# A change to a kernel

A Trainium2 kernel in raw Bass. Each change is traced through the code before it is run; then its result is given, and at the end why.

## The inputs

The reference program's inputs, by name, type and shape:

~~~text
L0_attn_a_x: float32 [4, 512, 128]
L0_attn_a_q_w: float32 [16, 64, 128]
L0_attn_a_q_b: float32 [16, 1, 64]
L0_attn_a_k_w: float32 [16, 64, 128]
L0_attn_a_k_b: float32 [16, 1, 64]
L0_attn_a_v_w: float32 [16, 64, 128]
L0_attn_a_v_b: float32 [16, 1, 64]
L0_attn_a_l_w: float32 [128, 1024]
L0_attn_a_l_b: float32 [1, 128]
L0_attn_b_w_attn: float32 [384, 128]
L0_attn_b_w_proj: float32 [128, 128]
L0_ffn_Wr: float32 [128, 16]
L0_ffn_Wg: float32 [16, 128, 64]
L0_ffn_Wu: float32 [16, 128, 64]
L0_ffn_Wd: float32 [16, 64, 128]
L0_ffn_Sg: float32 [128, 128]
L0_ffn_Su: float32 [128, 128]
L0_ffn_Sd: float32 [128, 128]
L1_attn_a_slope_rate: float32 [8, 1, 1]
L1_attn_a_qkvu_w: float32 [512, 128]
L1_attn_a_qkvu_b: float32 [512]
L1_attn_a_out_w: float32 [128, 128]
L1_attn_a_out_b: float32 [128]
L1_attn_a_theta: float32 [8, 1, 16]
L1_attn_b_w_norm_in: float32 [128]
L1_attn_b_w_norm_out: float32 [128]
L1_attn_b_router_w1: float32 [128, 64]
L1_attn_b_router_w2: float32 [64, 3]
L1_attn_b_router_b2: float32 [3]
L1_attn_b_ttt_w1: float32 [128, 32]
L1_attn_b_ttt_b1: float32 [32]
L1_attn_b_ttt_w2: float32 [32, 32]
L1_attn_b_ttt_b2: float32 [32]
L1_attn_b_lambdas: float32 [8]
L1_attn_b_slr_wq1: float32 [128, 32]
L1_attn_b_slr_wq2: float32 [128, 32]
L1_attn_b_slr_wk1: float32 [128, 32]
L1_attn_b_slr_wk2: float32 [128, 32]
L1_attn_b_slr_wv: float32 [128, 32]
L1_attn_b_slr_wo: float32 [32, 128]
L1_attn_b_slr_lam: float32 []
L1_attn_b_landmarks: float32 [64, 128]
L1_attn_b_mix_w: float32 [256, 128]
L1_attn_b_bus_compress: float32 [128, 128]
L1_attn_b_bus_expand: float32 [128, 128]
L1_attn_b_bus_publish: float32 [128, 128]
L1_ffn_W1: float32 [512, 128]
L1_ffn_b1: float32 [512]
L1_ffn_W2: float32 [128, 512]
L1_ffn_b2: float32 [128]
L2_attn_a_Wq: float32 [128, 128]
L2_attn_a_bq: float32 [128]
L2_attn_a_Wk: float32 [128, 128]
L2_attn_a_bk: float32 [128]
L2_attn_a_Wv: float32 [128, 128]
L2_attn_a_bv: float32 [128]
L2_attn_a_Wo: float32 [128, 128]
L2_attn_a_bo: float32 [128]
L2_attn_a_beta: float32 [1]
L2_attn_b_in_proj_w: float32 [512, 128]
L2_attn_b_conv_w: float32 [256, 4]
L2_attn_b_conv_b: float32 [256]
L2_attn_b_x_proj_w: float32 [96, 256]
L2_attn_b_dt_proj_w: float32 [256, 64]
L2_attn_b_dt_proj_b: float32 [256]
L2_attn_b_A_log: float32 [256, 16]
L2_attn_b_D: float32 [256]
L2_attn_b_out_proj_w: float32 [128, 256]
L2_ffn_gate_w: float32 [8, 128]
L2_ffn_gate_b: float32 [8]
L2_ffn_w1: float32 [8, 128, 176]
L2_ffn_b1: float32 [8, 176]
L2_ffn_w3: float32 [8, 128, 176]
L2_ffn_b3: float32 [8, 176]
L2_ffn_w2: float32 [8, 176, 128]
L2_ffn_b2: float32 [8, 128]
L2_ffn_sw1: float32 [128, 176]
L2_ffn_sb1: float32 [176]
L2_ffn_sw3: float32 [128, 176]
L2_ffn_sb3: float32 [176]
L2_ffn_sw2: float32 [176, 128]
L2_ffn_sb2: float32 [128]
L3_attn_a_qkv_w: float32 [128, 384]
L3_attn_a_qkv_b: float32 [384]
L3_attn_a_out_w: float32 [128, 128]
L3_attn_a_out_b: float32 [128]
L3_attn_b_in_proj_w: float32 [128, 512]
L3_attn_b_conv_w: float32 [256, 1, 4]
L3_attn_b_conv_b: float32 [256]
L3_attn_b_x_proj_w: float32 [256, 96]
L3_attn_b_dt_proj_w: float32 [64, 256]
L3_attn_b_dt_proj_b: float32 [256]
L3_attn_b_A_log: float32 [256, 16]
L3_attn_b_D_param: float32 [256]
L3_attn_b_out_proj_w: float32 [256, 128]
L3_ffn_wf: float32 [128, 128]
L3_ffn_uf: float32 [128, 128]
L3_ffn_bf: float32 [128]
L3_ffn_wi: float32 [128, 128]
L3_ffn_ui: float32 [128, 128]
L3_ffn_bi: float32 [128]
L3_ffn_wc: float32 [128, 128]
L3_ffn_uc: float32 [128, 128]
L3_ffn_bc: float32 [128]
L3_ffn_wo: float32 [128, 128]
L3_ffn_uo: float32 [128, 128]
L3_ffn_bo: float32 [128]
L3_ffn_in_c: float32 [128]
~~~

## The kernel

This version passes the check below. Parts that the changes do not touch are left out, as marked.

~~~python
from contextlib import ExitStack
import numpy as np
import concourse.bass as bass
from concourse import mybir
F32 = mybir.dt.float32
BF16 = mybir.dt.bfloat16
ALU = mybir.AluOpType
ACT = mybir.ActivationFunctionType
AX = mybir.AxisListType
B, S, D = 4, 512, 128
P = 128
TT = S // P
# ... lines 13 to 17 left out
        self.sem, self.per = sem, per
    def at(self, b, k):
        return b * self.per + k
class Layer:
    def __init__(self, nc, name, core, groups, **signals):
        self.nc, self.name, self.core = nc, name, core
# ... lines 24 to 34 left out
    def sb(self, key, shape, dt=F32):
        return self.ctx.enter_context(self.nc.sbuf_tensor(f"{self.name}_{key}", shape, dt))
    def ps(self, key, shape, dt=F32):
        return self.ctx.enter_context(self.nc.psum_tensor(f"{self.name}_{key}", shape, dt))
    def close(self):
        self.ctx.close()
        self.core.spent = self.sems
# ... lines 42 to 52 left out
    def w(self, group, name, lo=0, hi=None):
        at, rows, width = self.columns[group][name]
        hi = width if hi is None else hi
        return self.weights[group][0:rows, at + lo:at + hi]
    def all_rows(self, group, name):
        at, _, width = self.columns[group][name]
# ... lines 59 to 64 left out
    L = Layer(nc, name, core, [],
              centred=B,
              square=B,
              kept=B,
              var=B,
              eps=B,
# ... lines 71 to 83 left out
            def _(pe):
                for step in range(B + 3):
                    if step < B:
                        pe.matmul(banks[:, step, :], core.w("const", "centre"), core.x[:, step * S:(step + 1) * S],
                                  start=True, stop=True).then_inc(L["centred"].sem, 1)
                    b = step - 1
                    if 0 <= b < B:
                        pe.wait_ge(L["square"].sem, L["square"].at(0, b + 1))
                        for t in range(TT):
                            mm = pe.matmul(ps_var[:, b, t:t + 1], square[:, b, t * P:(t + 1) * P],
                                           core.w("const", "mean", 0, 1), start=True, stop=True)
                        mm.then_inc(L["var"].sem, 1)
                    b = step - 3
                    if b >= 0:
                        pe.wait_ge(L["diag"].sem, L["diag"].at(0, b + 1))
                        pe.wait_ge(L["kept"].sem, L["kept"].at(0, b + 1))
                        pe.matmul(banks[:, b, :], core.w("const", "ones"), diag[:, b, :, :], start=True, stop=True)\
                            .then_inc(L["spread"].sem, 1)
            @block.scalar
            def _(act):
                for b in range(B):
                    act.wait_ge(L["centred"].sem, L["centred"].at(0, b + 1))
                    act.activation(square[:, b, :], banks[:, b, :], ACT.Square).then_inc(L["square"].sem, 1)
# ... lines 107 to 127 left out
                        dve.wait_ge(L["spread"].sem, L["spread"].at(0, b + 1))
# ... lines 129 to 131 left out
            def _(pool):
                for b in range(B):
                    pool.wait_ge(L["eps"].sem, L["eps"].at(0, b + 1))
                    pool.tensor_tensor(small[:, 1, b, :], small[:, 0, b, :], core.w("const", "minus_half", 0, TT), ALU.pow)\
                        .then_inc(L["rstd"].sem, 1)
# ... lines 137 to 142 left out
        self.L, self.banks, self.steps, self.last = L, banks, steps, last
# ... lines 144 to 161 left out
        L, n = self.L, b - self.first
# ... lines 163 to 194 left out
        pool.tensor_tensor(self.small[:, 1, :], self.small[:, 0, :], self.L.core.w("const", "minus_half", 0, TT), ALU.pow)\
# ... lines 196 to 200 left out
        dve.tensor_tensor(self.diag_sb[:, :, :], self.L.core.w("const", "eye").unsqueeze(1).to_broadcast([P, TT, P]),
                          self.small[:, 1, :].unsqueeze(2).to_broadcast([P, TT, P]), ALU.mult)\
# ... lines 203 to 215 left out
HEADS, HD = 16, 64
def query_softmax_attention(nc, core, name, inner):
    PAIRS = HEADS // 2
# ... lines 219 to 221 left out
    L = Layer(nc, name, core, ["mha"], **NextNorm.SIGNALS,
              v_ps=2 * TT * B, v_sb=2 * TT * B, qk_ps=2 * GROUPS, qk_sb=2 * GROUPS,
              scores=STEPS, top=STEPS, shift=STEPS, probs=2 * STEPS, inverse=STEPS, vs=STEPS,
              ctx_ps=STEPS, ctx_sb=GROUPS, joined=GROUPS, done=GROUPS)
    with L.ctx:
        w = lambda n, lo, hi: core.w("mha", n, lo, hi)
        scale = float(HD) ** -0.5
# ... lines 229 to 389 left out
            def _(act):
                bias_qk(act, 0)
                exps(act, 0)
                exps(act, 1)
                bias_qk(act, 1)
                for p in range(SLOTS):
                    g, odd = divmod(p, 2)
                    if p + 1 < SLOTS:
                        exps(act, 2 * p + 2)
                        exps(act, 2 * p + 3)
                    if odd and g + 2 < GROUPS:
                        bias_qk(act, g + 2)
                    if finished(p, 3) is not None:
                        nx.square(act, finished(p, 3))
                if inner == B:
                    nx.square(act, B - 1)
# ... lines 406 to 444 left out
            def _(pool):
                for p in range(SLOTS):
                    scale_v(pool, 2 * p)
                    scale_v(pool, 2 * p + 1)
                    if finished(p, 5) is not None:
                        nx.rstd(pool, finished(p, 5))
                if inner == B:
                    nx.rstd(pool, B - 1)
# ... lines 453 to 455 left out
def routed_ffn(nc, core, name, group, E, routed, shared, gated, inner, last_in):
    NT = routed + shared
    N = B * NT
    PARTS = 3 * E
    NTOK = B * TT
    L = Layer(nc, name, core, [group], **NextNorm.SIGNALS, **NextNorm.LAST,
              logits=1, route=23, expd=1, turned=1, parts_in=1, weights=B, weights_in=B,
              up=N, first=N, product=N, silu=N, spread=B * routed, hidden=B * routed, down=N, added=B, cast=4, done=B)
    with L.ctx:
# ... lines 465 to 470 left out
        parts_wide = L.sb("parts", [P, NTOK, P], BF16)
        parts = parts_wide[:, :, 0:PARTS].rearrange("p t (a e) -> p t a e", e=E)
# ... lines 473 to 530 left out
                .then_inc(L["spread"].sem, 1)
# ... lines 532 to 585 left out
            dve.wait_ge(L["spread"].sem, L["spread"].at(0, routed_before(n) + 1))
# ... lines 587 to 698 left out
            def _(act):
                if last_in:
                    late.square(act, B - 1)
                for n in range(END):
                    if n < N:
                        factor(act, n)
                        if gated and n:
                            silu(act, n - 1)
                    elif gated and n == N:
                        silu(act, N - 1)
                    if n == 4:
                        act.wait_ge(L["route"].sem, L["route"].at(0, 2))
                        act.activation(e[:, :, :], e[:, :, :], ACT.Exp).then_inc(L["expd"].sem, 1)
                    if n == 11:
                        take_parts(act)
                    if gated and 12 <= n < 12 + B:
                        take_weights(act, n - 12)
                    if normed(n, 2) is not None:
                        nx.square(act, normed(n, 2))
                if inner == B:
                    nx.square(act, B - 1)
# ... lines 720 to 767 left out
            def _(pool):
                pool.tensor_copy(eye16[:, :], eye).then_inc(L["cast"].sem, 1)
                pool.memset(parts_wide[:, :, :], 0.0).then_inc(L["cast"].sem, 1)
                if last_in:
                    late.rstd(pool, B - 1)
                pool.memset(cw_rows[:, :], 0.0).then_inc(L["cast"].sem, 1)
                pool.tensor_copy(pick16[:, :], core.all_rows(group, "pick")).then_inc(L["cast"].sem, 1)
                for b in range(inner):
                    nx.rstd(pool, b)
    L.close()
KH, KHD = 16, 8
KJ, KG = 4, 4
# ... lines 780 to 790 left out
def keep_attention(nc, core, name, inner, last_in):
    ROUNDS = DROPPED // 8
    PAIRS = B * KJ * TT
    SLOTS = B * KT * TT
    L = Layer(nc, name, core, ["keep", "bitffn"], **NextNorm.SIGNALS, **NextNorm.LAST, eye16=1, later16=1, blank=3, rowsum=2, total=1, gamma=2, scaled=2, rounded=2, clipped=2, ones_first=1, ones_rows=2 * B - 1, v_one=1,
              front=2 * B, high=2 * B, rest=2 * B, mid=2 * B, low=2 * B, loaded=16 * 24 * B,
              s1=B * SPB, top1=B * SPB, exp1=B * KJ * 16, fold1=B * KJ, sum1=B * KJ * 2, total1=B * KJ * 2, inv1=B * KJ * TT, hits=B * KJ * TT,
              choice=2 * ROUNDS + 13, masked0=64, masked1=64, masked2=64, masked3=64,
              s2=SLOTS, top2=SLOTS, lower=4 * B * KT, rows=B * KT, q2=B * KT,
              st=2 * SLOTS, exp2=2 * SLOTS, av=PAIRS, c_sb=B * KJ, c_turn=B * KJ, c_inv=B * KJ, c_out=B * KJ,
              pv=B, v=B, o_turn=B, o_sb=B, projected=B, done=B)
    with L.ctx:
        w = lambda n, *a: core.w("keep", n, *a)
        scale = float(KHD) ** -0.5
        eye = core.w("const", "eye")
        eye16, later16 = L.sb("eye16", [P, P], BF16), L.sb("later16", [P, P], BF16)
        parts = L.sb("parts", [P, 2, 3, S], BF16)
# ... lines 808 to 816 left out
        low = L.sb("low", [P, 2, TT, P], BF16)
# ... lines 818 to 829 left out
        probs1, at = {}, 0
# ... lines 831 to 857 left out
                .then_inc(L["front"].sem, 1)
        def high_part(act, b, i):
            n = 2 * b + i
            act.wait_ge(L["front"].sem, L["front"].at(0, n + 1))
# ... lines 862 to 868 left out
                dve.wait_ge(L["low"].sem, L["low"].at(0, n - 1))
# ... lines 870 to 881 left out
                .then_inc(L["low"].sem, 1)
# ... lines 883 to 909 left out
            sync.wait_ge(L["low"].sem, L["low"].at(0, n + 1))
# ... lines 911 to 1024 left out
            dve.tensor_tensor_scan(cum, core.w("const", "ones_s", 0, OLD), eq, 0.0, ALU.mult, ALU.add)\
# ... lines 1026 to 1350 left out
                            pool.tensor_copy(stack[:, b, i, :, :].bitcast(F32), core.w("const", ("q_ones", "k_ones")[i])
                                             .unsqueeze(2).to_broadcast([P, KT, S // 2]))\
# ... lines 1353 to 1369 left out
            def _(sync):
                for b in range(B):
                    for i in range(2):
                        if b or i == 0:
                            load_stacks(sync, b, i)
                load_masks(sync)
    L.close()
LH, LHD = 8, 16
FG = 2
HG = LH // FG
LROWS = 32
def linear_attention(nc, core, name, inner, last_in):
    L = Layer(nc, name, core, ["light"], **NextNorm.SIGNALS, **NextNorm.LAST, masks=LH, growth=1, blank=2, angle=16, table=FG,
              proj=4 * B, feats=4 * B, rot=4 * B, pv=B, v=B, vpad=B, v_late=B, vw=B, pu=B, u=B,
              kturn=FG * B, ktok=FG * B, states=B, state=B,
              energy=FG * B, masked=LH * B, mixed=B, square=B, gated=B,
              var=B, eps=B, rstd=B, diag=B, spread=B, scaled=B, projected=B, done=B)
    with L.ctx:
# ... lines 1388 to 1398 left out
        state = L.sb("state", [P, 2, FG, TT, HG * LHD])
# ... lines 1400 to 1402 left out
        front = L.ps("front", [P, 2, S])
# ... lines 1404 to 1424 left out
                    pe.wait_ge(L["state"].sem, L["state"].at(0, b))
# ... lines 1426 to 1468 left out
            pe.wait_ge(L["state"].sem, L["state"].at(0, b + 1))
# ... lines 1470 to 1494 left out
                .then_inc(L["spread"].sem, 1)
# ... lines 1496 to 1526 left out
            dve.tensor_scalar(t0, core.w("const", "token"), w("theta", j, j + 1), None, ALU.mult)\
# ... lines 1528 to 1571 left out
                .then_inc(L["state"].sem, 1)
# ... lines 1573 to 1583 left out
            dve.wait_ge(L["spread"].sem, L["spread"].at(0, b))
# ... lines 1585 to 1587 left out
            dve.wait_ge(L["spread"].sem, L["spread"].at(0, b + 1))
# ... lines 1589 to 1720 left out
                        pool.tensor_tensor(sums[:, 1, :], sums[:, 0, :], core.w("const", "minus_half", 0, TT), ALU.pow)\
# ... lines 1722 to 1749 left out
    L = Layer(nc, name, core, ["bitffn"], **NextNorm.SIGNALS, **NextNorm.LAST, up=N, hidden=N, down=N, done=B)
# ... lines 1751 to 1777 left out
            def _(pe):
                if last_in:
                    late.centre(pe, B - 1)
                for n in range(END):
                    if n < N:
                        widen(pe, n)
                    if 0 <= n - 2 < N:
                        narrow(pe, n - 2)
                    if n == 2 and last_in:
                        late.var(pe, B - 1)
                    if n == 5 and last_in:
                        late.spread(pe, B - 1)
                    if normed(n, 3) is not None:
                        if last_in:
                            pe.wait_ge(L["in_xn"].sem, L["in_xn"].at(0, 1))
                        nx.centre(pe, normed(n, 3))
                    if normed(n, 5) is not None:
                        nx.var(pe, normed(n, 5))
                    if normed(n, 7) is not None:
                        nx.spread(pe, normed(n, 7))
            @block.scalar
            def _(act):
                if last_in:
                    late.square(act, B - 1)
                for n in range(END):
                    if n < N:
                        m = n % FT
                        act.wait_ge(L["up"].sem, L["up"].at(0, n + 1))
                        act.wait_ge(L["down"].sem, L["down"].at(0, max(n - 2, 0)))
                        act.activation(h[:, n % 3, :], up[:, n % 3, :], ACT.Relu, bias=b1[:, m:m + 1])\
                            .then_inc(L["hidden"].sem, 1)
                    if normed(n, 4) is not None:
                        nx.square(act, normed(n, 4))
            @block.vector
            def _(dve):
                if last_in:
                    late.keep(dve, B - 1)
                    late.eps(dve, B - 1)
                    late.diag(dve, B - 1)
                    late.scale(dve, B - 1)
                for n in range(END):
                    if normed(n, 2) is not None or n == N + 2 and inner < B:
                        b = (n - 2) // FT - 1
                        x = core.x[:, b * S:(b + 1) * S]
                        dve.wait_ge(L["down"].sem, L["down"].at(0, FT * (b + 1)))
                        dve.scalar_tensor_tensor(out=x, in0=out[:, b % 2, :], scalar=b2, in1=x, op0=ALU.add,
                                                 op1=ALU.add).then_inc(L["done"].sem, 1)
                    if normed(n, 8) is not None:
                        nx.scale(dve, normed(n, 8))
                    if normed(n, 4) is not None:
                        nx.keep(dve, normed(n, 4))
                    if normed(n, 6) is not None:
                        nx.eps(dve, normed(n, 6))
                        nx.diag(dve, normed(n, 6))
            @block.gpsimd
            def _(pool):
                if last_in:
                    late.rstd(pool, B - 1)
                for b in range(inner):
                    nx.rstd(pool, b)
# ... lines 1838 to 1841 left out
def landmark_layer(nc, core, name, inner, last_in):
    NU = B * TT
    L = Layer(nc, name, core, ["slr"], **NextNorm.SIGNALS, **NextNorm.LAST, lam=2, chain=3, chain_sb=3,
              sq=B, var=B, eps=B, rstd=B, diag=B, spread=B, xl=B, drive=B, ema=B, wide_q=B,
              q=B, q_sb=B, k=B, k_sb=B, v_ps=B, v_sb=B,
              hid=1, hid_sb=2, lscore=1, arc=8, lexp=1, wide=3, logit=1, router=7, rexp=1,
              scores=NU, highest=NU, top=NU, probs=2 * NU, ratio=2 * NU, mixp=NU, turn=NU, turn_sb=NU,
              averaged=B, inv=B, ctx=B, ctx_turn=B, ctx_sb=B, slr=B, joined=2 * B, mix=B, sq_out=B, mix_sb=B,
              var_out=B, eps_out=B, rstd_out=B, diag_out=B, spread_out=B, scaled=B, result=B, bus=B, bus_sb=B,
              done=B)
    with L.ctx:
# ... lines 1853 to 1877 left out
        drive = (joined, mix)
# ... lines 1879 to 2080 left out
        def scan(dve, b):
            dve.wait_ge(L["drive"].sem, L["drive"].at(0, b + 1))
            dve.tensor_tensor_scan(ema[:, b, :], lam_row[:, :], drive[b % 2][:, :], 0.0, ALU.mult, ALU.add)\
                .then_inc(L["ema"].sem, 1)
# ... lines 2085 to 2089 left out
        def widen(dve):
# ... lines 2091 to 2095 left out
            dve.tensor_tensor(wide[:, :, :], hid[:, 0, :].unsqueeze(2).to_broadcast([64, B, P]),
                              hid[:, 1, :].unsqueeze(2).to_broadcast([64, B, P]), ALU.mult).then_inc(L["wide"].sem, 1)
# ... lines 2098 to 2193 left out
        with nc.Block() as block:
# ... lines 2195 to 2306 left out
            def _(dve):
                dve.tensor_copy(lam_row[:, :], w("lam").to_broadcast([P, S])).then_inc(L["lam"].sem, 1)
# ... lines 2309 to 2378 left out
            def _(pool):
# ... lines 2380 to 2383 left out
                def widen_last(b):
                    pool.wait_ge(L["xl"].sem, L["xl"].at(0, b + 1))
                    pool.tensor_copy(qwide[:, b, :], xl[:, b, S - 1:S].to_broadcast([P, P])).then_inc(L["wide_q"].sem, 1)
# ... lines 2387 to 2407 left out
def pair_attention(nc, core, name, inner, last_in):
# ... lines 2409 to 2411 left out
    with L.ctx:
# ... lines 2413 to 2509 left out
        with nc.Block() as block:
# ... lines 2511 to 2534 left out
            def _(act):
                act.activation(col[:, 0, 2:3], w("beta"), ACT.Exp).then_inc(L["expb"].sem, 1)
                if last_in:
                    late.square(act, B - 1)
                for a in range(B + 2):
                    o = a - 1
                    if is_batch(a):
                        soften(act, a, k, "k", ps_k, "soft_k", 1)
                        take_v(act, a)
                        soften(act, a, q, "q", ps_q, "soft_q", 0)
                    if normed(o):
                        nx.square(act, o)
# ... lines 2547 to 2594 left out
            def _(pool):
                if last_in:
                    late.rstd(pool, B - 1)
                for b in range(inner):
                    nx.rstd(pool, b)
    L.close()
def cell(nc, core, name, last_in):
    L = Layer(nc, name, core, ["cell"], **NextNorm.LAST, start=1, gates=3 * B, opened=3 * B, kept=B, new=B, state=B,
              first=B, answer=B, answered=B, done=B)
    with L.ctx:
# ... lines 2605 to 2607 left out
        ps = L.ps("ps", [P, 2, 3, S])
        out = L.ps("out", [P, 2, S])
# ... lines 2610 to 2612 left out
        def from_input(pe, b):
# ... lines 2614 to 2617 left out
            for j, m in enumerate(("wf", "wi", "wc")):
                pe.matmul(ps[:, b % 2, j, :], w(m), xn(b), start=True, stop=False)
        def from_state(pe, b):
            pe.wait_ge(L["start"].sem, L["start"].at(0, 1))
            pe.wait_ge(L["state"].sem, L["state"].at(0, b))
            for j, m in enumerate(("uf", "ui", "uc")):
                pe.matmul(ps[:, b % 2, j, :], w(m), c[:, :], start=False, stop=True).then_inc(L["gates"].sem, 1)
# ... lines 2625 to 2629 left out
        def answer_state(pe, b):
            pe.wait_ge(L["state"].sem, L["state"].at(0, B))
            pe.matmul(out[:, b % 2, :], w("uo"), c[:, :], start=False, stop=True).then_inc(L["answer"].sem, 1)
        with nc.Block() as block:
# ... lines 2634 to 2657 left out
            def _(act):
                if last_in:
                    late.square(act, B - 1)
                for b in range(B):
                    for j, (to, fn, bias) in enumerate(((f, ACT.Sigmoid, "bf"), (i_, ACT.Sigmoid, "bi"),
                                                        (n_, ACT.Tanh, "bc"))):
                        act.wait_ge(L["gates"].sem, L["gates"].at(0, 3 * b + j + 1))
                        if j == 0:
                            act.wait_ge(L["kept"].sem, L["kept"].at(0, b))
                        if j == 1:
                            act.wait_ge(L["new"].sem, L["new"].at(0, b))
                        act.activation(to[:, :], ps[:, b % 2, j, :], fn, bias=w(bias)).then_inc(L["opened"].sem, 1)
                for b in range(B):
                    act.wait_ge(L["answer"].sem, L["answer"].at(0, b + 1))
                    act.wait_ge(L["done"].sem, L["done"].at(0, max(b - 1, 0)))
                    if b == 0:
                        act.wait_ge(L["state"].sem, L["state"].at(0, B))
                    act.activation(h[:, b % 2, :], out[:, b % 2, :], ACT.Tanh, bias=w("bo"))\
                        .then_inc(L["answered"].sem, 1)
            @block.vector
            def _(dve):
                dve.tensor_copy(c[:, :], w("in_c").to_broadcast([P, S])).then_inc(L["start"].sem, 1)
# ... lines 2680 to 2682 left out
                for b in range(B):
                    dve.wait_ge(L["opened"].sem, L["opened"].at(0, 3 * b + 1))
                    dve.wait_ge(L["start"].sem, L["start"].at(0, 1))
                    dve.wait_ge(L["state"].sem, L["state"].at(0, b))
# ... lines 2687 to 2691 left out
                    dve.tensor_tensor(c[:, :], ig[:, :], h[:, 0, :], ALU.add).then_inc(L["state"].sem, 1)
# ... lines 2693 to 2700 left out
            def _(pool):
                if last_in:
                    late.rstd(pool, B - 1)
    L.close()
DI, NS, CONV, RANK = 256, 16, 4, 64
CT = DI // P
def state_space(nc, core, name, g, inner, last_in):
    PAIRS = B * NS
    RING = 3
    L = Layer(nc, name, core, [g], **NextNorm.SIGNALS, **NextNorm.LAST, consts=1, a_exp=1, a_neg=1, taps=CT,
              skip_diag=CT,
# ... lines 2712 to 2719 stand in the diff
        w = lambda n, *at: core.w(g, n, *at)
        w_taps = L.sb("w_taps", [P, CONV, DI])
        skip_diag = L.sb("skip_diag", [P, CT, P])
        zs, delta = (L.sb(n, [P, 2, CT, S]) for n in ("zs", "delta"))
        u, du = (L.sb(n, [P, CT, S]) for n in ("u", "du"))
        low = L.sb("low", [P, S])
        rest = low[R:2 * R, :]
# ... lines 2727 to 2751 stand in the diff
                pe.wait_ge(L["soft_pos"].sem, L["soft_pos"].at(b, CT))
            if b == 1 and t == 0 and last_in:
# ... lines 2754 to 2762 left out
        def project_x(pe, b, t, taps):
            if taps[0] == 0 and b == 1 and t == 0:
                pe.wait_ge(L["soft_abs"].sem, L["soft_abs"].at(0, CT))
                pe.wait_ge(L["soft_pos"].sem, L["soft_pos"].at(0, CT))
# ... lines 2767 to 2772 left out
            ps = x_bank(b, t)
            for back in taps:
                mm = pe.matmul(ps[:, back:], w_taps[:, CONV - 1 - back, t * P:(t + 1) * P],
# ... lines 2776 to 2779 left out
        def project_low(pe, b):
# ... lines 2781 to 2784 left out
            mm.then_inc(L["low"].sem, 1)
        def project_delta(pe, b, t):
            pe.wait_ge(L["low_sb"].sem, L["low_sb"].at(b, 1))
            if b and t:
                pe.wait_ge(L["soft_abs"].sem, L["soft_abs"].at(b, t))
                pe.wait_ge(L["soft_pos"].sem, L["soft_pos"].at(b, t))
            pe.matmul(pre_bank(b, t), core.all_rows(g, "w_dt")[P - RANK:, t * P:(t + 1) * P], low[P - RANK:, :],
                      start=True, stop=True).then_inc(L["pre"].sem, 1)
        def project_out(pe, b):
            pe.wait_ge(L["gated"].sem, L["gated"].at(b, CT))
            if b + 2 < B:
                pe.wait_ge(L["soft_abs"].sem, L["soft_abs"].at(b + 2, CT))
                pe.wait_ge(L["soft_pos"].sem, L["soft_pos"].at(b + 2, CT))
            if b == B - 2:
                pe.wait_ge(L["nx_xn"].sem, L["nx_xn"].at(0, 1))
            if b == B - 1:
                pe.wait_ge(L["nx_xn"].sem, L["nx_xn"].at(0, B - 1))
# ... lines 2802 to 2822 stand in the diff
                pe.wait_ge(L["gated"].sem, L["gated"].at(b - 1, t + 1))
            else:
                pe.wait_ge(L["skip_diag"].sem, L["skip_diag"].at(0, t + 1))
            pe.matmul(py[:, t, :], skip_diag[:, t, :], u[:, t, :], start=True, stop=False, skip_group_check=True)
        def add_up(pe, k):
            pe.wait_ge(L["read"].sem, L["read"].at(0, k + 1))
            for t in range(CT):
                mm = pe.matmul(py[:, t, :], eye, read[:, k % 2, t, :], start=False, stop=k % NS == NS - 1,
                               skip_group_check=True)
            mm.then_inc(L["summed"].sem, 1)
        def between(pe, b, n):
            if b + 1 < B:
# ... lines 2835 to 2839 left out
                    project_delta(pe, b + 1, (n - 7) // 2)
                if n == 11 and b:
# ... lines 2842 to 2847 stand in the diff
                    if n == 13:
                        late.spread(pe, B - 1)
# ... lines 2850 to 2874 left out
        def raw_z(act, b, t):
# ... lines 2876 to 2878 left out
            act.activation(zs[:, b % 2, t, :], front[:, :], ACT.Copy).then_inc(L["zraw"].sem, 1)
        def raw_x(act, b):
            act.wait_ge(L["xps"].sem, L["xps"].at(b, 1))
            act.wait_ge(L["du"].sem, L["du"].at(b - 1, CT))
            act.wait_ge(L["summed"].sem, L["summed"].at(b - 1, 1))
            act.activation(u[:, 0, :], front[:, :], ACT.Identity, bias=w("conv_b", 0, 1)).then_inc(L["xraw"].sem, 1)
        def silu_z(act, b, t):
            if b:
                act.wait_ge(L["zraw"].sem, L["zraw"].at(b - 1, t + 1))
                act.activation(zs[:, b % 2, t, :], zs[:, b % 2, t, :], ACT.Silu).then_inc(L["zs"].sem, 1)
            else:
                act.wait_ge(L["zps"].sem, L["zps"].at(0, t + 1))
                act.activation(zs[:, 0, t, :], z_bank(0, t), ACT.Silu).then_inc(L["zs"].sem, 1)
        def silu_x(act, b, t):
            act.wait_ge(L["xps"].sem, L["xps"].at(b, t + 1))
            if b:
                act.wait_ge(L["du"].sem, L["du"].at(b - 1, CT))
                act.wait_ge(L["summed"].sem, L["summed"].at(b - 1, 1))
# ... lines 2897 to 2901 left out
        def magnitude(act, b, t):
            act.wait_ge(L["pre"].sem, L["pre"].at(b, t + 1))
            if b >= 2:
                act.wait_ge(L["decay"].sem, L["decay"].at(b - 1, 0))
            act.activation(delta[:, b % 2, t, :], pre_bank(b, t), ACT.Abs, bias=w("dt_b", t, t + 1))\
                .then_inc(L["soft_abs"].sem, 1)
        def positive_part(act, b, t):
            act.wait_ge(L["pre"].sem, L["pre"].at(b, t + 1))
            if b:
                act.wait_ge(L["delta"].sem, L["delta"].at(b - 1, t + 1))
            act.activation(positive[:, t, :], pre_bank(b, t), ACT.Relu, bias=w("dt_b", t, t + 1))\
                .then_inc(L["soft_pos"].sem, 1)
        def soft_exp(act, b, t):
            act.wait_ge(L["soft_abs"].sem, L["soft_abs"].at(b, t + 1))
            act.activation(delta[:, b % 2, t, :], delta[:, b % 2, t, :], ACT.Exp, scale=-1.0)\
                .then_inc(L["soft_exp"].sem, 1)
        def soft_log(act, b, t):
            act.wait_ge(L["soft_exp"].sem, L["soft_exp"].at(b, t + 1))
            act.activation(delta[:, b % 2, t, :], delta[:, b % 2, t, :], ACT.Ln, bias=1.0)\
                .then_inc(L["soft_log"].sem, 1)
        def copy_low(act, b):
            act.wait_ge(L["low"].sem, L["low"].at(b, 1))
# ... lines 2924 to 2950 stand in the diff
            dve.wait_ge(L["split"].sem, L["split"].at(b, 1))
            dve.tensor_tensor(rest[:, :], low[0:R, :], hi, ALU.subtract).then_inc(L["split"].sem, 1)
            dve.wait_ge(L["split"].sem, L["split"].at(b, 2))
            dve.tensor_copy(to[R:2 * R, :], rest[:, :]).then_inc(L["split"].sem, 1)
            dve.tensor_copy(mid[:, :], rest[:, :]).then_inc(L["split"].sem, 1)
            dve.wait_ge(L["split"].sem, L["split"].at(b, 4))
            dve.tensor_tensor(to[2 * R:3 * R, :], rest[:, :], mid[:, :], ALU.subtract).then_inc(L["split"].sem, 1)
        def add_positive(dve, b, t):
            dve.wait_ge(L["soft_log"].sem, L["soft_log"].at(b, t + 1))
# ... lines 2960 to 2975 stand in the diff
            dve.tensor_tensor(read[:, k % 2, :, :], state[:, k % 2, :, :],
                              pc[:, :].unsqueeze(1).to_broadcast([P, CT, S]), ALU.mult).then_inc(L["read"].sem, 1)
        def gate(dve, b):
            for t in range(CT):
                dve.wait_ge(L["summed"].sem, L["summed"].at(b, NS))
                dve.wait_ge(L["zs"].sem, L["zs"].at(b, t + 1))
                if b:
                    dve.wait_ge(L["projected"].sem, L["projected"].at(b - 1, 1))
                dve.tensor_tensor(y[:, t, :], py[:, t, :], zs[:, b % 2, t, :], ALU.mult).then_inc(L["gated"].sem, 1)
# ... lines 2985 to 2987 left out
        with nc.Block() as block:
            @block.tensor
            def _(pe):
# ... lines 2991 to 2994 left out
                    project_z(pe, 0, t)
                project_low(pe, 0)
# ... lines 2997 to 3006 stand in the diff
                    b, n = divmod(k, NS)
                    if k + 1 < PAIRS:
                        spread_c(pe, k + 1)
                    if b and n == 0:
# ... lines 3011 to 3018 stand in the diff
                    nx.centre(pe, B - 1)
                    nx.var(pe, B - 1)
                    nx.spread(pe, B - 1)
            @block.scalar
            def _(act):
# ... lines 3024 to 3029 left out
                    magnitude(act, 0, t)
                for t in range(CT):
# ... lines 3032 to 3047 stand in the diff
                    if ahead:
                        if n == 3:
# ... lines 3050 to 3074 left out
            def _(dve):
                for t in range(CT):
                    dve.tensor_tensor(w_taps[:, :, t * P:(t + 1) * P],
                                      w("w_in", t * P, (t + 1) * P).unsqueeze(1).to_broadcast([P, CONV, P]),
# ... lines 3079 to 3082 left out
                        .then_inc(L["skip_diag"].sem, 1)
                split_parts(dve, 0)
                for t in range(CT):
# ... lines 3086 to 3091 stand in the diff
                    add_positive(dve, 0, t)
                dve.wait_ge(L["delta"].sem, L["delta"].at(0, CT))
                dve.wait_ge(L["u"].sem, L["u"].at(0, CT))
# ... lines 3095 to 3102 stand in the diff
                        gate(dve, b - 1)
                    if b + 1 < B:
                        if n == 8:
# ... lines 3106 to 3142 left out
                read_out(dve, PAIRS - 1)
# ... lines 3144 to 3147 left out
                if inner == B:
                    nx.keep(dve, B - 1)
# ... lines 3150 to 3159 stand in the diff
                        for t in range(CT if b else 1):
                            pool.wait_ge(L["delta"].sem, L["delta"].at(b, t + 1))
                            pool.wait_ge(L["u"].sem, L["u"].at(b, t + 1))
                            pool.wait_ge(L["drive"].sem, L["drive"].at(b, 0))
# ... lines 3164 to 3174 stand in the diff
                    if b == B - 1 and n in (6, 12):
                        nx.rstd(pool, n // 6 - 1)
# ... lines 3177 to 3183 left out
VARIANTS = 4
def elu_attention(nc, core, name, inner, last_in):
    L = Layer(nc, name, core, ["elu"], **NextNorm.SIGNALS, **NextNorm.LAST, blank=3,
              pq=B, pk=B, relu=2 * B, expo=2 * B, feats=2 * B, variant=B, pv=B, v=B, kturn=B, ktok=B,
              states=B, state=(TT - 1) * B, energy=VARIANTS * B, masked=4 * VARIANTS * B, mixed=VARIANTS * B,
              c_sb=VARIANTS * B, c_turn=VARIANTS * B, norm=2 * VARIANTS * B, outs=VARIANTS * B,
              turned=B, outs_sb=B, projected=B, done=B)
    with L.ctx:
# ... lines 3192 to 3197 left out
        state = L.sb("state", [P, 2, TT - 1, VARIANTS, P])
# ... lines 3199 to 3202 left out
        front = L.ps("front", [P, 2, S])
        heads = L.ps("heads", [P, 4, S])
        pmix, last = L.ps("mix", [P, S]), L.ps("last", [P, S])
# ... lines 3206 to 3211 left out
        def project_q(pe, b):
            if b == B - 1 and last_in:
                pe.wait_ge(L["in_xn"].sem, L["in_xn"].at(0, 1))
            if b:
                pe.wait_ge(L["state"].sem, L["state"].at(0, (TT - 1) * b))
# ... lines 3217 to 3253 left out
        def mix(pe, b, j):
            n = VARIANTS * b + j
            if j == 0:
                pe.wait_ge(L["state"].sem, L["state"].at(0, (TT - 1) * (b + 1)))
            pe.wait_ge(L["masked"].sem, L["masked"].at(0, 4 * (n + 1)))
            pe.wait_ge(L["c_sb"].sem, L["c_sb"].at(0, n))
            for t in range(1, TT):
                pe.matmul(pmix[:, tok(t)], state[:, b % 2, t - 1, j, :], feats[:, b % 2, 0, tok(t)],
# ... lines 3262 to 3297 left out
        def expand(act, b, i):
# ... lines 3299 to 3304 left out
            act.activation(expo[:, i, :], front[:, i, :], ACT.Exp, bias=w(bias)).then_inc(L["expo"].sem, 1)
        def take_keys(act, b):
            act.wait_ge(L["kturn"].sem, L["kturn"].at(0, b + 1))
            act.wait_ge(L["states"].sem, L["states"].at(0, b))
            act.activation(ktok[:, :, :], front[:, 1, :].rearrange("p (t c) -> p t c", t=TT), ACT.Copy)\
                .then_inc(L["ktok"].sem, 1)
        def take_mix(act, b, j):
# ... lines 3312 to 3314 left out
            act.activation(c_sb[:, :], pmix[:, :], ACT.Copy).then_inc(L["c_sb"].sem, 1)
        def take_outs(act, b):
            act.wait_ge(L["turned"].sem, L["turned"].at(0, b + 1))
            act.wait_ge(L["projected"].sem, L["projected"].at(0, b))
            act.activation(outs_t[:, :], front[:, 1, :], ACT.Copy).then_inc(L["outs_sb"].sem, 1)
# ... lines 3320 to 3336 left out
        def take_states(dve, b):
            by_head = lambda m: m.rearrange("p (r j e) -> p r j e", r=4, j=VARIANTS)
            for t in range(1, TT):
# ... lines 3340 to 3343 left out
                dve.tensor_tensor(state[:, b % 2, t - 1, :, :].rearrange("p j (r w) -> p r j w", r=4)[:, :, :, 0:EW],
                                  by_head(front[:, 0, at:at + EH * EW]), by_head(core.w("const", "block16")),
                                  ALU.mult).then_inc(L["state"].sem, 1)
        def mask(dve, b, j):
            n = VARIANTS * b + j
            for r in range(4):
# ... lines 3350 to 3352 left out
                dve.tensor_tensor(energy[:, j % 2, r, :].rearrange("p (t c) -> p t c", t=TT),
                                  heads[:, r, :].rearrange("p (t c) -> p t c", t=TT),
                                  core.w("const", "upper").unsqueeze(1).to_broadcast([P, TT, P]), ALU.mult)\
# ... lines 3356 to 3379 left out
        with nc.Block() as block:
# ... lines 3381 to 3494 left out
            def _(pool):
                pool.memset(vaug[:, :, :, :, 0:EW], 1.0).then_inc(L["blank"].sem, 1)
                pool.memset(vaug[:, :, :, :, EW:EROWS], 0.0).then_inc(L["blank"].sem, 1)
                pool.memset(state[:, :, :, :, :], 0.0).then_inc(L["blank"].sem, 1)
                if last_in:
                    late.rstd(pool, B - 1)
                for a in range(B + 2):
                    o = a - 2
                    if is_batch(a):
                        pool.wait_ge(L["feats"].sem, L["feats"].at(0, 2 * a + 2))
                        if a >= 2:
                            pool.wait_ge(L["energy"].sem, L["energy"].at(0, VARIANTS * (a - 1)))
                        for j in range(VARIANTS):
                            made = pool.tensor_scalar(kvar[:, a % 2, j, :], feats[:, a % 2, 1, :],
                                                      core.w("const", "variant", j, j + 1), None, ALU.mult)
                        made.then_inc(L["variant"].sem, 1)
                    if normed(o):
                        nx.rstd(pool, o)
# ... lines 3513 to 3568 left out
            def _(sync):
                sync.dma_start(x[:, :], x_in).then_inc(landed["x"], 16)
                for g in order:
                    sync.dma_start(weights[g][:, :], groups_in[g]).then_inc(landed[g], 16)
                sync.wait_ge(landed["x"], 16)
                sync.wait_ge(landed["const"], 16)
# ... lines 3575 to 3583 left out
                    def _(sync):
                        for g in late:
                            sync.dma_start(weights[g][:, :], groups_in[g]).then_inc(landed[g], 16)
# ... lines 3587 to 3593 left out
            def _(sync):
                sync.dma_start(out, x[:, :]).then_inc(stored, 16)
                sync.wait_ge(stored, 16)
            @block.gpsimd
            def _(pool):
                core.clear_spent(nc)
# ... lines 3600 to 3718 left out
def pack(matrices):
    at, columns, parts = 0, {}, []
# ... lines 3721 to 3748 left out
~~~

## The check

Each version is built for the chip and then run in the instruction-level simulator with its race detector on. The run must end, and the outputs must be finite and agree with the reference within bounds. A version can fail by a data race, a semaphore race, a deadlock, NaN or inf, wrong values, a read of memory that it has not written, or a refusal by the build. The simulator fills memory that was never written with NaN and refuses most reads of bytes that still belong to an earlier tile.

## Change 1, to the kernel above

~~~diff
--- before.py
+++ after.py
@@ -2712,8 +2712,8 @@
               xps=CT, xraw=1, u=CT, zps=CT, zraw=CT, zs=CT,
               low=1, low_sb=1, split=5,
               pre=CT, soft_abs=CT, soft_exp=CT, soft_log=CT, soft_pos=CT, delta=CT, du=CT,
-              rows_b=NS, bsb=NS, rows_c=NS,
-              decay=2 * NS, drive=NS, state=2 * NS, read=NS, summed=NS,
+              rows_out=16, bsb0=16, bsb1=16, bsb2=16, rows_c=NS, zeroed=1,
+              decay=2 * NS, drive=NS, state=NS, read=NS, summed=NS,
               gated=CT, projected=1, done=1)
     with L.ctx:
         R = 2 * NS
@@ -2727,25 +2727,26 @@
         mid_all = L.sb("mid", [2 * R, S], BF16)
         mid = mid_all[R:2 * R, :]
         parts = L.sb("parts", [3 * R, 2, S], BF16)
-        spread16 = L.sb("spread16", [3 * R, R, P], BF16)
+        spread16 = L.sb("spread16", [3 * R, NS, P], BF16)
+        scratch = nc.dram_tensor(f"{name}_rows", (B, NS * S), F32, kind="Internal").ap()
         a = L.sb("a", [P, CT, NS])
-        bsb = L.sb("bsb", [P, RING, S])
+        bsb = L.sb("bsb", [P, RING, 2, S])
         drive = L.sb("drive", [P, RING, CT, S])
         state, read = (L.sb(n, [P, 2, CT, S]) for n in ("state", "read"))
         y = L.sb("y", [P, CT, S])
         positive = L.sb("positive", [P, CT, S])
-        decay, py = L.ps("decay", [P, RING, S]), L.ps("py", [P, CT, S])
-        pc, pb, front = (L.ps(n, [P, S]) for n in ("pc", "pb", "front"))
+        decay, py = L.ps("decay", [P, 2, CT, S]), L.ps("py", [P, CT, S])
+        pc, front = (L.ps(n, [P, S]) for n in ("pc", "front"))
         kept, square = L.sb("kept", [P, 1, S]), L.sb("square", [P, S])
         nx = NextNorm(L, front[:, :], buffers=(kept, square, square[:, :].rearrange("p (t q) -> p t q", q=P)))
         late = NextNorm(L, front[:, :], last=True, shared=nx)
         eye = core.w("const", "eye")
         def x_bank(b, t):
-            return decay[:, 0, :] if b == 0 and t == 1 else front[:, :]
+            return decay[:, 0, 0, :] if b == 0 and t == 1 else front[:, :]
         def pre_bank(b, t):
-            return decay[:, 0, :] if b == 0 and t == 0 else front[:, :]
+            return decay[:, 0, 0, :] if b == 0 and t == 0 else front[:, :]
         def z_bank(b, t):
-            return front[:, :] if b else decay[:, 1 + t, :]
+            return front[:, :] if b else decay[:, 1, t, :]
         def project_z(pe, b, t):
             if b and t == 0:
                 pe.wait_ge(L["soft_abs"].sem, L["soft_abs"].at(b, CT))
@@ -2802,21 +2803,13 @@
             for t in range(CT):
                 mm = pe.matmul(front[:, :], w("w_out", t * P, (t + 1) * P), y[:, t, :], start=t == 0, stop=t == CT - 1)
             mm.then_inc(L["projected"].sem, 1)
-        def spread_b(pe, k):
-            b, n = divmod(k, NS)
-            if n == 0:
-                pe.wait_ge(L["split"].sem, L["split"].at(b, 5))
-            if k:
-                pe.wait_ge(L["bsb"].sem, L["bsb"].at(0, k))
-            pe.matmul(pb[:, :], spread16[:, n, :], parts[:, b % 2, :], start=True, stop=True)\
-                .then_inc(L["rows_b"].sem, 1)
         def spread_c(pe, k):
             b, n = divmod(k, NS)
             if n == 0:
                 pe.wait_ge(L["split"].sem, L["split"].at(b, 5))
             if k:
                 pe.wait_ge(L["read"].sem, L["read"].at(0, k))
-            pe.matmul(pc[:, :], spread16[:, NS + n, :], parts[:, b % 2, :], start=True, stop=True)\
+            pe.matmul(pc[:, :], spread16[:, n, :], parts[:, b % 2, :], start=True, stop=True)\
                 .then_inc(L["rows_c"].sem, 1)
         def add_skip(pe, b, t):
             if b:
@@ -2842,6 +2835,8 @@
                     project_out(pe, b - 1)
                 if b == 0 and last_in:
                     if n == 10:
+                        pe.wait_ge(L["soft_abs"].sem, L["soft_abs"].at(1, CT))
+                        pe.wait_ge(L["soft_pos"].sem, L["soft_pos"].at(1, CT))
                         late.centre(pe, B - 1)
                     if n == 11:
                         late.var(pe, B - 1)
@@ -2924,27 +2919,21 @@
             if b:
                 act.wait_ge(L["split"].sem, L["split"].at(b - 1, 5))
                 act.wait_ge(L["pre"].sem, L["pre"].at(b - 1, CT))
+                act.wait_ge(L["rows_out"].sem, L["rows_out"].at(b, 0))
             act.activation(low[:, :], front[:, :], ACT.Copy).then_inc(L["low_sb"].sem, 1)
-        def copy_b(act, k):
-            act.wait_ge(L["rows_b"].sem, L["rows_b"].at(0, k + 1))
-            if k >= RING:
-                act.wait_ge(L["drive"].sem, L["drive"].at(0, k - RING + 1))
-            act.activation(bsb[:, k % RING, :], pb[:, :], ACT.Copy).then_inc(L["bsb"].sem, 1)
         def decays(act, k, t):
             b, n = divmod(k, NS)
-            s = k * CT + t
             if n == 0:
                 act.wait_ge(L["delta"].sem, L["delta"].at(b, t + 1))
-            if s >= RING:
-                act.wait_ge(L["state"].sem, L["state"].at(0, s - RING + 1))
-            act.activation(decay[:, s % RING, :], delta[:, b % 2, t, :], ACT.Exp, scale=a[:, t, n:n + 1])\
+            if k >= 2:
+                act.wait_ge(L["state"].sem, L["state"].at(0, k - 1))
+            act.activation(decay[:, k % 2, t, 1:], delta[:, b % 2, t, 1:], ACT.Exp, scale=a[:, t, n:n + 1])\
                 .then_inc(L["decay"].sem, 1)
         def split_parts(dve, b):
             to, hi = parts[:, b % 2, :], parts[0:R, b % 2, :]
             dve.wait_ge(L["low_sb"].sem, L["low_sb"].at(b, 1))
             if b >= 2:
                 dve.wait_ge(L["rows_c"].sem, L["rows_c"].at(b - 1, 0))
-                dve.wait_ge(L["rows_b"].sem, L["rows_b"].at(b - 1, 0))
             if b:
                 dve.wait_ge(L["split"].sem, L["split"].at(b, 0))
             dve.tensor_copy(hi, low[0:R, :]).then_inc(L["split"].sem, 1)
@@ -2960,16 +2949,17 @@
             dve.wait_ge(L["soft_pos"].sem, L["soft_pos"].at(b, t + 1))
             dve.tensor_tensor(delta[:, b % 2, t, :], delta[:, b % 2, t, :], positive[:, t, :], ALU.add)\
                 .then_inc(L["delta"].sem, 1)
-        def scan(dve, k, t):
-            s = k * CT + t
-            dve.wait_ge(L["decay"].sem, L["decay"].at(0, s + 1))
+        def scan(dve, k):
+            dve.wait_ge(L["decay"].sem, L["decay"].at(0, CT * (k + 1)))
             dve.wait_ge(L["drive"].sem, L["drive"].at(0, k + 1))
             if k >= 2:
                 dve.wait_ge(L["read"].sem, L["read"].at(0, k - 1))
-            dve.tensor_tensor_scan(state[:, k % 2, t, :], decay[:, s % RING, :], drive[:, k % RING, t, :], 0.0,
+            dve.tensor_tensor_scan(state[:, k % 2, :, :].rearrange("p t s -> p (t s)"),
+                                   decay[:, k % 2, :, :].rearrange("p t s -> p (t s)"),
+                                   drive[:, k % RING, :, :].rearrange("p t s -> p (t s)"), 0.0,
                                    ALU.mult, ALU.add).then_inc(L["state"].sem, 1)
         def read_out(dve, k):
-            dve.wait_ge(L["state"].sem, L["state"].at(0, CT * (k + 1)))
+            dve.wait_ge(L["state"].sem, L["state"].at(0, k + 1))
             dve.wait_ge(L["rows_c"].sem, L["rows_c"].at(0, k + 1))
             if k >= 2:
                 dve.wait_ge(L["summed"].sem, L["summed"].at(0, k - 1))
@@ -2997,10 +2987,7 @@
                 for t in range(CT):
                     project_delta(pe, 0, t)
                 pe.wait_ge(L["consts"].sem, L["consts"].at(0, 1))
-                spread_b(pe, 0)
                 spread_c(pe, 0)
-                for k in range(1, 4):
-                    spread_b(pe, k)
                 for t in range(CT):
                     add_skip(pe, 0, t)
                 for k in range(PAIRS):
@@ -3011,8 +2998,6 @@
                         for t in range(CT):
                             add_skip(pe, b, t)
                     add_up(pe, k)
-                    if k + 4 < PAIRS:
-                        spread_b(pe, k + 4)
                     between(pe, b, n)
                 project_out(pe, B - 1)
                 if inner == B:
@@ -3032,16 +3017,14 @@
                     soft_exp(act, 0, t)
                 act.activation(a[:, :, :], w("a_log").rearrange("p (t n) -> p t n", t=CT), ACT.Exp)\
                     .then_inc(L["a_exp"].sem, 1)
-                copy_b(act, 0)
                 for t in range(CT):
                     soft_log(act, 0, t)
                 act.wait_ge(L["a_neg"].sem, L["a_neg"].at(0, 1))
+                act.wait_ge(L["zeroed"].sem, L["zeroed"].at(0, 1))
                 for k in range(PAIRS):
                     b, n = divmod(k, NS)
                     ahead = b + 1 < B
                     decays(act, k, 0)
-                    if k + 1 < PAIRS:
-                        copy_b(act, k + 1)
                     decays(act, k, 1)
                     if n in (1, 2) and b:
                         raw_z(act, b, n - 1)
@@ -3086,6 +3069,9 @@
                     dve.wait_ge(L["soft_abs"].sem, L["soft_abs"].at(0, t + 1))
                     dve.tensor_scalar(positive[:, t, :], pre_bank(0, t), w("dt_b", t, t + 1), 0.0, ALU.add, ALU.max)\
                         .then_inc(L["soft_pos"].sem, 1)
+                dve.wait_ge(L["zs"].sem, L["zs"].at(0, CT))
+                dve.wait_ge(L["soft_pos"].sem, L["soft_pos"].at(0, CT))
+                dve.memset(decay[:, :, :, 0:1], 0.0).then_inc(L["zeroed"].sem, 1)
                 dve.wait_ge(L["a_exp"].sem, L["a_exp"].at(0, 1))
                 dve.tensor_scalar(a[:, :, :], a[:, :, :], -1.0, None, ALU.mult).then_inc(L["a_neg"].sem, 1)
                 for t in range(CT):
@@ -3095,8 +3081,7 @@
                 dve.tensor_tensor(du[:, 1, :], delta[:, 0, 1, :], u[:, 1, :], ALU.mult).then_inc(L["du"].sem, 1)
                 for k in range(PAIRS):
                     b, n = divmod(k, NS)
-                    for t in range(CT):
-                        scan(dve, k, t)
+                    scan(dve, k)
                     if k:
                         read_out(dve, k - 1)
                     if b and n == 1:
@@ -3150,10 +3135,23 @@
                     nx.eps(dve, B - 1)
                     nx.diag(dve, B - 1)
                     nx.scale(dve, B - 1)
+            @block.sync
+            def _(sync):
+                for b in range(B):
+                    sync.wait_ge(L["low_sb"].sem, L["low_sb"].at(b, 1))
+                    sync.dma_start(scratch[b].rearrange("(n s) -> n s", s=S), low[0:NS, :]).then_inc(L["rows_out"].sem, 16)
+                    sync.wait_ge(L["rows_out"].sem, L["rows_out"].at(b, 16))
+                    for h in range(NS // 2):
+                        j = b * NS // 2 + h
+                        if j >= RING:
+                            sync.wait_ge(L["drive"].sem, L["drive"].at(0, 2 * (j - RING + 1)))
+                        sync.dma_start(bsb[:, j % RING, :, :].rearrange("p i s -> p (i s)"),
+                                       scratch[b, 2 * h * S:2 * (h + 1) * S].unsqueeze(0).to_broadcast([P, 2 * S]))\
+                            .then_inc(L[f"bsb{j % RING}"].sem, 16)
             @block.gpsimd
             def _(pool):
-                pool.tensor_copy(spread16[:, :, :], core.w("const", "spread").unsqueeze(2)
-                                 .to_broadcast([3 * R, R, P])).then_inc(L["consts"].sem, 1)
+                pool.tensor_copy(spread16[:, :, :], core.w("const", "spread")[:, NS:].unsqueeze(2)
+                                 .to_broadcast([3 * R, NS, P])).then_inc(L["consts"].sem, 1)
                 for k in range(PAIRS):
                     b, n = divmod(k, NS)
                     if n == 0:
@@ -3164,11 +3162,11 @@
                             pool.tensor_tensor(du[:, t, :], delta[:, b % 2, t, :], u[:, t, :], ALU.mult)\
                                 .then_inc(L["du"].sem, 1)
                         pool.wait_ge(L["du"].sem, L["du"].at(b, CT))
-                    pool.wait_ge(L["bsb"].sem, L["bsb"].at(0, k + 1))
+                    pool.wait_ge(L[f"bsb{k // 2 % RING}"].sem, L[f"bsb{k // 2 % RING}"].at(k // 2 // RING, 16))
                     if k >= RING:
-                        pool.wait_ge(L["state"].sem, L["state"].at(0, CT * (k - RING + 1)))
+                        pool.wait_ge(L["state"].sem, L["state"].at(0, k - RING + 1))
                     pool.tensor_tensor(drive[:, k % RING, :, :], du[:, :, :],
-                                       bsb[:, k % RING, :].unsqueeze(1).to_broadcast([P, CT, S]), ALU.mult)\
+                                       bsb[:, k // 2 % RING, k % 2, :].unsqueeze(1).to_broadcast([P, CT, S]), ALU.mult)\
                         .then_inc(L["drive"].sem, 1)
                     if k == 15 and last_in:
                         late.rstd(pool, B - 1)
~~~

### Trace

1. The diff in order.
- Signals: `rows_b` and `bsb` go. `rows_out`, `bsb0`, `bsb1` and `bsb2` come with 16 per batch, `zeroed` with 1, and `state` falls from 2*NS to NS.
- Buffers: `spread16` halves, DRAM `scratch` is new, `bsb` is [P,3,2,S]. PSUM `decay` is [P,2,CT,S] and `pb` is gone.
- `x_bank`, `pre_bank` and `z_bank` move to `decay[:,0,0]` and `decay[:,1,t]`.
- `spread_b` goes, and `spread_c` indexes column n.
- `late.centre` gains two waits, and `copy_low` waits `rows_out`.
- `copy_b` goes, and `decays` writes columns 1 onward of slot k%2.
- `split_parts` drops a wait. `scan` becomes one instruction over 1024 elements, and `read_out` counts states by k+1.
- The vector queue gains a memset of `decay` column 0, and the scalar queue waits for it.
- A new sync program stores and reloads the rows. The pool fills `spread16` from `[:, NS:]` and reads `bsb` by pairs.

2. Space. PSUM before: 3+2+3 = 8 banks. Now: `decay` 4, `py` 2, `pc` 1, `front` 1 = 8 banks. SBUF per partition: `bsb` goes from 6144 to 12288 bytes and `spread16` from 8192 to 4096, so growth is 2048 bytes. Some of the other allocations are left out, so no total can be formed. Semaphores grow by three in a layer.

3. Is the joined scan right? At s=0 of t=0 the result is 0*0+drive. At element 512 the decay is zero, so the result is `drive[t=1, s=0]`, which is what an initial 0.0 gave before. The element stays zero, since ACT writes only `1:`. The matmul uses of these banks are all under b == 0. One input is PSUM and one SBUF, which fits the one-PSUM-input rule. The read spans two banks; the Trainium skill (Advanced Engine Details) says trn2 reads several PSUM banks with one instruction. Shapes are [P,1024] three times.

4. Does the memset collide? It touches four banks. Banks (1,0) and (1,1) held z and are released by `zs` 2. Bank (0,0) held x then pre. Pre is read by `magnitude`, which `soft_abs` waits on DVE cover, and by DVE itself, which `soft_pos` 2 covers. Bank (0,1) has had no user. ACT enters only after `zeroed` 1. The scan's read of the memset is a same-engine dependency, which queue order alone does not make safe. The chain is `zeroed` to ACT to `decay` 2 to scan 0, so it is ordered.

5. Can ACT hang on `zeroed`? DVE needs `zs` at 2, which ACT issues for batch 0. Those `silu_z` calls are in unprinted lines. The printed end of the prologue goes straight from the waits into `for k`, and the first decays formerly overwrote the z banks, so the calls stand before it. The memset needs nothing that follows ACT's wait.

6. Decay ring. k=0 and 1 have no state wait. k=2 waits `state` 1, scan 0 done. k=17 waits 16, scan 15 done. k=63 waits 62, scan 61 done. Each last used slot k%2. Scan k waits `decay` 2(k+1), both halves. So ACT and DVE are never in one decay bank together. `drive`: k=3 waits `state` 1, scan 0; k=63 waits 61, scan 60. `state[k%2]` still waits `read` k-1. `read_out(k)` waits `state` k+1, its own scan.

7. Sync, first trips. b=0: `low_sb` 1, store rows 0..15 of `low` to `scratch[0]` as [16,512], wait `rows_out` 16. Then j=0,1,2 load slots 0,1,2. j=3 waits `drive` 2, which is pair 0 finished. j=7 waits 10. At b=1, j=8 waits 12. The last, j=31, waits 58, meaning k=56 and 57, pair 28, whose slot 28%3=1 equals 31%3. So the slot is free every time. Source and destination are both [128,1024] fp32, source step zero; a repeated source is allowed.

8. Pool waits. k=0: `bsb0` 16. k=6: j=3, `bsb0` at(1,16)=32. k=63: j=31, `bsb1` at(10,16)=176. The sync side has issued j=1,4,...,31, 11 loads, 176. Could two DMAs in flight share a semaphore? Load j needs the drives of j-3, which waited for load j-3 in full. One is in flight per semaphore, which answers the skill's DMA warning. The DRAM read follows the full `rows_out` count.

9. Is row n the B row? `spread16[:, n]` for n below NS picked B and `NS + n` picked C; the parts are splits of `low[0:R]`, so `low[0:NS]` is taken as the B rows in order. The constant's contents are left out. Pair j holds rows 2h and 2h+1, and k%2 chooses. The new `[:, NS:]` makes column n the old NS+n, so C agrees.

10. Who overwrites `low`? DVE writes `rest`, rows 32..63, not 0..15. The next `copy_low(b)` waits `rows_out` 16b, the store of b-1. For b=2 that needs store 1, issued once j=7 has `drive` 10 and `low_sb` is 2; ACT reaches this in batch 1. No cycle.

11. What went with `spread_b`? Its `bsb` wait told PE that ACT was well ahead. Formerly at k, `spread_b(k+4)` waited for `copy_b(k+3)`, ACT step k+2, so ACT steps through k+1 were finished. Now `add_up(k)` waits `read` k+1, and read_out k follows scan k+1, so ACT is past `decays(k+1, 1)` and steps through k are finished. One step of slack is lost, and this matters for bank `front`.

12. Front uses. `project_delta(1, 1)` is at n=9, and `late.centre` at n=10 overwrites front; the new waits for `soft_abs` and `soft_pos` at(1,CT)=4 close it. `project_delta` with t=1 waits both for t=0. `project_out` at n=11 waits for b+2 at CT, the current batch plus one. `project_z` waits `soft_abs`. `raw_z` at n=1 and 2 is finished when PE passes add_up of that n. `project_x` and NextNorm waits are partly left out, so they stay uncertain; the back-to-back centre, var, spread at the end suggest NextNorm waits for itself.

13. Could the new wait at n=10 hang? PE has done `add_up(10)` and `spread_c(11)`. DVE can reach read_out 11 and scan 12; ACT can issue decays up to 13. The old version let ACT reach step 12 before this centre, with both softplus reads already over, so nothing of the centre stands before them. No cycle.

14. `parts`: `split_parts(2)` waits `rows_c` 16, the spread_c calls of batch 0; its `rows_b` reader no longer exists. Closed. At layer end sync has waited its last store and pool its last load, so no DMA outlives the block.

15. Weighing. No fault is found in the printed lines. The riskiest new access is the broadcast load into `bsb` slot j%3, closed by `at(0, 2 * (j - RING + 1))`. What remains is a front-bank race through lost slack in unprinted waits, then space. The forecast is a pass.

Verdict before the run: it passes the check (chance of passing: 77 in 100).

### Result

The version passed the check. It also gave the right result on a Trainium2 chip.

## Why change 1 passed

A near version failed with a data race:

~~~text
PsumBankConflict: PSUM bank conflict (core 0): Activation READ(l10_front) and the earlier PE WRITE(l10_front) both use PSUM bank 7, partitions 0-31, and nothing orders them: the earlier instruction is PE instruction #4142 and engine Activation is only synchronized with PE instructions through #4138.
Prior Instruction I-16308 :  PE Matmult wait:S[l10_in_xn]>=0 out=[dt.float32@l10_front_set:[[512, 128], [1, 512]]] in=[dt.float32@x_set+1536:[[2048, 128], [1, 512]], dt.float32@w_const_set+128:[[2650, 128], [1, 128]]] start_tensor_calc=True stop_tensor_calc=True tile_size=(128, 128) tile_position=(0, 0)  update:S[l10_in_centred]++1
[cut]
~~~

From that version to this one:

~~~diff
--- before.py
+++ after.py
@@ -2836,4 +2836,6 @@
                 if b == 0 and last_in:
                     if n == 10:
+                        pe.wait_ge(L["soft_abs"].sem, L["soft_abs"].at(1, CT))
+                        pe.wait_ge(L["soft_pos"].sem, L["soft_pos"].at(1, CT))
                         late.centre(pe, B - 1)
                     if n == 11:
~~~

The change removes `spread_b`, and its wait on `bsb` had been holding PE behind ACT. In the kernel before the change, PE at n=10 had issued `spread_b(14)`. That waited for `copy_b(13)`, which stands in ACT step 12, so ACT steps through 11 were over. Now `add_up(10)` waits for `read` 11. `read_out(10)` follows scan 11, which needs both decays of ACT step 11, so only the steps through 10 are sure to be over.

`project_delta(1, 1)` puts its result in `front` at n=9. `magnitude` and `positive_part` read it on ACT, and `late.centre(pe, B - 1)` overwrites `front` at n=10. The waits on `soft_abs` and `soft_pos` at(1, CT), both 4, put those reads first.

The near version differs only by these two waits. Its message names PE #4142, whose input `x_set+1536` is batch 3, so it is the centre matmul, against an ACT read of `l10_front`, with ACT synchronized only through #4138. The ACT instruction is not printed; it is likely one of the two softplus reads of t=1, probably in step 11. The message supplies the rule: two engines on one PSUM bank and the same partitions need an order. The PSUM page of the Trainium skill says the same.

The trace in hindsight. The forecast was right. Steps 11 and 12 decided it: one ACT step of slack lost, and `soft_abs` and `soft_pos` at 4 closing `front` before the centre.

Step 1 is false in "16 per batch" for the `bsb` signals: it is 16 per load. Batch 0 alone gives `bsb0` three loads (j=0, 3, 6), 48, and the layer gives `bsb0` and `bsb1` 11 loads each and `bsb2` 10.

Steps 5, 9 and 13 rested partly on left-out lines: the place of `silu_z`, the order of the B rows, and where the softplus reads stand. Steps 2 and 12 left the space total and some `front` waits open. The run settles these for this version: it built, raised no race and agreed with the reference. Step 15 ranked the `bsb` load riskiest; the near version broke at `front`.

To carry over. When a change removes a producer whose wait also held one engine behind another, recount how far the other engine is then known to be, and check each remaining reuse of a shared PSUM bank against that count.
